# A change to a kernel

A Trainium2 kernel in raw Bass. Each change is traced through the code before it is run; then its result is given, and at the end why.

## The inputs

From the reference program:

~~~python
kernel_name = 'mk_flamingo_gated_d2_seqx_r4_b09ec0'
~~~

The reference program's inputs, by name, type and shape:

~~~text
x: float32 [32, 256, 256]
ctx_1024: float32 [32, 120, 256]
mask_BxS2_bf1: bool [32, 120]
g_xattn: float32 [2]
g_ffn: float32 [2]
L0_xattn_g_x: float32 [256]
L0_xattn_b_x: float32 [256]
L0_xattn_g_l: float32 [256]
L0_xattn_b_l: float32 [256]
L0_xattn_w_q: float32 [256, 512]
L0_xattn_w_kv: float32 [256, 1024]
L0_xattn_w_out: float32 [512, 256]
L0_xattn_g_o: float32 [256]
L0_xattn_b_o: float32 [256]
L0_ffn_Wr: float32 [256, 8]
L0_ffn_br: float32 [8]
L0_ffn_W1: float32 [8, 256, 1024]
L0_ffn_b1: float32 [8, 1024]
L0_ffn_W2: float32 [8, 1024, 256]
L0_ffn_b2: float32 [8, 256]
L1_xattn_Wq: float32 [256, 256]
L1_xattn_bq: float32 [256]
L1_xattn_Wk: float32 [256, 256]
L1_xattn_bk: float32 [256]
L1_xattn_Wv: float32 [256, 256]
L1_xattn_bv: float32 [256]
L1_xattn_Wo: float32 [256, 256]
L1_xattn_bo: float32 [256]
L1_ffn_Wr: float32 [256, 8]
L1_ffn_router_bias: float32 [8]
L1_ffn_Wg: float32 [4, 256, 128]
L1_ffn_Wu: float32 [4, 256, 128]
L1_ffn_Wd: float32 [4, 128, 256]
L1_ffn_conv_w: float32 [4, 1, 256]
L1_ffn_conv_b: float32 [256]
~~~

## The kernel

This version passes the check below. Parts that the changes do not touch are left out, as marked.

~~~python
from contextlib import ExitStack
import numpy as np
import concourse.bass as bass
from concourse import mybir
F32 = mybir.dt.float32
F32R = mybir.dt.float32r
BF16 = mybir.dt.bfloat16
U8 = mybir.dt.uint8
U16 = mybir.dt.uint16
U32 = mybir.dt.uint32
ALU = mybir.AluOpType
ACT = mybir.ActivationFunctionType
AX = mybir.AxisListType
B, S, D = 32, 256, 256
# ... lines 15 to 17 left out
QT = S // P
# ... lines 19 to 23 left out
E0, CAP = 8, max(1, int(S / 8 * 1.25))
# ... lines 25 to 33 left out
def at_least(eng, sem, value):
    if not (isinstance(value, int) and value <= 0):
        eng.wait_ge(sem, value)
def by_itself(eng, waited):
    eng.sem_inc(waited, 1)
def batches(eng, step, tail=1):
# ... lines 40 to 54 left out
        nc.tensor.matmul(bank, stationary, moving, start=True, stop=True)
# ... lines 56 to 66 left out
N_ROUTE = 11
def routing(nc, t, keep, ctx):
# ... lines 69 to 116 left out
    rT_ok, rT_out, logit_ok, count_ok, soft, le_ok, route, waited = (sem(s) for s in (
        "rT_ok", "rT_out", "logit_ok", "count_ok", "soft", "le_ok", "route", "waited"))
# ... lines 119 to 123 left out
    def rsqrt(eng, b, mean_var, mean_var_ok, n, v, v_ok, r, r_ok, scales, minus_mean=None, shift=None):
# ... lines 125 to 128 left out
        for lo, hi, rows, mul, add in scales:
            nc.gpsimd.tensor_scalar(v[0:rows, lo:hi], mean_var[0:rows, lo:hi, 1], mul, add,
                                    ALU.mult, ALU.add).then_inc(v_ok, 1)
            if shift is not None:
                nc.gpsimd.tensor_scalar(minus_mean[0:rows, lo:hi], mean_var[0:rows, lo:hi, 0], -1.0, 0.0,
                                        ALU.mult, ALU.add).then_inc(v_ok, 1)
        eng.wait_ge(v_ok, per * (b + 1))
# ... lines 136 to 145 left out
    def dispatch(eng, b, p, copies=range(QT * 2)):
        eng.wait_ge(route, N_ROUTE * (b + 1))
        eng.wait_ge(x2h_ok, QT * (b + 1))
        by_itself(eng, waited)
        for n in copies:
            nc.gpsimd.indirect_dma_start(
                out=t["slots"], out_offset=bass.IndirectOffsetOnAxis(ap=sidx[:, p, n:n + 1], axis=0),
                in_=x2h[:, p, n // 2], in_offset=None, bounds_check=E0 * SLOTS - 1,
                oob_is_err=False).then_inc(sent[p], 16)
# ... lines 155 to 161 left out
    def router_in(eng, b, bank=values):
# ... lines 163 to 185 left out
    def logits_in(eng, b, bank=values):
# ... lines 187 to 201 left out
    def choose(eng, b, part):
        if part == 0:
            at_least(eng, count_ok, b)
            eng.wait_ge(le_ok, b + 1)
        eng.wait_ge(soft, N_SOFT * b + (3, 4, 5, 6, 8, 10, 11, 13)[part])
        if part == 0:
            nc.vector.reduce_sum(lsum[:], le[:], AX.X).then_inc(soft, 1)
        elif part == 1:
            nc.vector.reciprocal(lsum[:], lsum[:]).then_inc(soft, 1)
        elif part == 2:
            nc.vector.tensor_tensor(pr[:], le[:], lsum[:].unsqueeze(2).to_broadcast([P, QT, E0]),
                                    ALU.mult).then_inc(soft, 1)
        elif part == 3:
            by_itself(eng, waited)
            for k in range(QT):
                nc.vector.max(top[:, k], pr[:, k]).then_inc(soft, 1)
        elif part == 4:
            by_itself(eng, waited)
            for k in range(QT):
                nc.vector.max_index(topi[:, k], top[:, k], pr[:, k]).then_inc(soft, 1)
        elif part == 5:
            nc.vector.tensor_copy(topf[:], topi[:, :, 0:2]).then_inc(soft, 1)
        elif part == 6:
            for k in range(QT):
                nc.vector.tensor_tensor(oh[:, k], iota_e[:].unsqueeze(1).to_broadcast([P, 2, E0]),
                                        topf[:, k].unsqueeze(2).to_broadcast([P, 2, E0]),
                                        ALU.is_equal).then_inc(soft, 1)
        else:
            nc.vector.tensor_tensor(ohs[:], oh[:, :, 0], oh[:, :, 1], ALU.add).then_inc(soft, 1)
    def counts_in(eng, b, bank=values):
        eng.wait_ge(soft, N_SOFT * (b + 1))
        eng.wait_ge(count_ok, b + 1)
        counts = bank[:, 0:QT * E0].rearrange("p (t e) -> p t e", t=QT)
        nc.vector.tensor_tensor(at_e[:], oh[:], counts.unsqueeze(2).to_broadcast([P, QT, 2, E0]),
                                ALU.mult).then_inc(route, 1)
    def place(eng, b, p, part):
        if part == 0:
            at_least(eng, sent[p], 16 * 2 * QT * (b // 2))
        eng.wait_ge(route, N_ROUTE * b + (1, 2, 4, 6, 8)[part])
        if part == 0:
            first_row = slot0[:, bass.ds(b, 1)].rearrange("p o e -> p (o e)")
            nc.vector.tensor_tensor(at_b[:].rearrange("p t k e -> p (t k) e"),
                                    oh[:].rearrange("p t k e -> p (t k) e"),
                                    first_row.unsqueeze(1).to_broadcast([P, QT * 2, E0]), ALU.mult).then_inc(route, 1)
        elif part == 1:
            nc.vector.reduce_sum(pos[:], at_e[:], AX.X).then_inc(route, 1)
            nc.vector.reduce_sum(base[:], at_b[:], AX.X).then_inc(route, 1)
        elif part == 2:
            nc.vector.tensor_scalar(kept[:], pos[:], float(CAP), None, ALU.is_lt).then_inc(route, 1)
            nc.vector.scalar_tensor_tensor(slot[:], pos[:], float(CAP - 1), base[:], ALU.min,
                                           ALU.add).then_inc(route, 1)
        elif part == 3:
            nc.vector.tensor_scalar(slot_s[:], kept[:], -float(NOWHERE), float(NOWHERE), ALU.mult,
                                    ALU.add).then_inc(route, 1)
            nc.vector.tensor_tensor(wsel[:], top[:, :, 0:2], kept[:], ALU.mult).then_inc(route, 1)
        else:
            nc.vector.tensor_tensor(sidx[:, p], slot[:].rearrange("p t k -> p (t k)"),
                                    slot_s[:].rearrange("p t k -> p (t k)"), ALU.add).then_inc(route, 1)
            nc.vector.tensor_scalar(keep["weight"][:, bass.ds(b, 1)].rearrange("p o n -> p (o n)"),
                                    wsel[:].rearrange("p t k -> p (t k)"), tgate[:, 2:3], None,
                                    ALU.mult).then_inc(route, 1)
            nc.vector.tensor_copy(keep["row"][:, bass.ds(b, 1)].rearrange("p o n -> p (o n)"),
                                  slot[:].rearrange("p t k -> p (t k)")).then_inc(route, 1)
    def router_turn(eng, b, p, bank=values):
        eng.wait_ge(x2h_ok, QT * (b + 1))
        if b == B - 1:
            eng.wait_ge(route, N_ROUTE * (b - 1) + 1)
# ... lines 269 to 273 left out
    def router_logits(eng, b, bank=values):
# ... lines 275 to 282 left out
    def router_count(eng, b, bank=values):
        eng.wait_ge(soft, N_SOFT * (b + 1))
        for i in range(QT):
            for k in range(i + 1):
                last = nc.tensor.matmul(bank[:, i * E0:(i + 1) * E0], tri[:, 0 if k == i else 1],
                                        ohs[:, k], start=k == 0, stop=k == i)
        last.then_inc(count_ok, 1)
    keep["routing"] = {
# ... lines 291 to 293 left out
        "x1_out": x1_out, "soft": soft, "route": route, "x2h_ok": x2h_ok, "logit_ok": logit_ok,
        "store": store, "rsqrt": rsqrt, "norm1": norm1, "norm2": norm2, "dispatch": dispatch,
        "x1_standardise": x1_standardise, "router_in": router_in, "router_exp": router_exp, "out_norm": out_norm,
        "x1_stat": x1_stat, "logits_in": logits_in, "logits_shift": logits_shift, "choose": choose,
        "counts_in": counts_in, "place": place, "router_turn": router_turn, "router_logits": router_logits,
        "router_count": router_count, "rT_out": rT_out,
    }
def attend(nc, t, keep):
    ctx = ExitStack()
    with ctx:
# ... lines 304 to 314 left out
        small_in, att_lo, mv1_ok, y1_ok, xb_ok, x1_ok, x1_out, soft, route, x2h_ok, logit_ok = (r[n] for n in (
            "small_in", "att_lo", "mv1_ok", "y1_ok", "xb_ok", "x1_ok", "x1_out", "soft", "route", "x2h_ok", "logit_ok"))
        sent = keep["sent"]
        store, rsqrt, norm1, norm2, dispatch = (r[n] for n in ("store", "rsqrt", "norm1", "norm2", "dispatch"))
        x1_standardise, router_in, router_exp = (r[n] for n in ("x1_standardise", "router_in", "router_exp"))
        out_norm, x1_stat, logits_in, logits_shift, choose, counts_in, place = (r[n] for n in (
            "out_norm", "x1_stat", "logits_in", "logits_shift", "choose", "counts_in", "place"))
        router_turn, router_logits, router_count = (r[n] for n in ("router_turn", "router_logits", "router_count"))
# ... lines 323 to 362 left out
        bank_a, bank_b = values, pb("a_work", [P, 512])
# ... lines 364 to 380 left out
        k_made, k_hi, q_made, q_hi, v_made, v_ok = (sem("a_" + s) for s in (
            "k_made", "k_hi", "q_made", "q_hi", "v_made", "v_ok"))
# ... lines 383 to 394 left out
        def live(b, last=B):
            return not isinstance(b, int) or 0 <= b < last
        def here(b):
            return live(b, B - 1)
        def routed(b):
            return live(b, B - 2)
# ... lines 401 to 406 left out
        def _(eng):
# ... lines 408 to 457 left out
                eng.dma_start(xr[:, p], t["x"][bass.ds(b, 1)].rearrange("o (k p) d -> p (o k) d", p=P)) \
                    .then_inc(xr_in[p], 16)
            def spread_shares(b, m):
                done = KI * b + m
                eng.wait_ge(rden_ok, done + 1)
                for g in range(0, P, 32):
                    eng.dma_start(t["shares"][m, :, g:g + 32], rden_rows[g:g + 2 * QT, m % 2]).then_inc(share_out, 16)
                eng.wait_ge(share_out, 64 * (done + 1))
                at_least(eng, att_ok, done - KI + 1)
                for a in range(2):
                    eng.dma_start(share[64 * a:64 * a + 64, m],
                                  t["shares"][m, QT * a:QT * (a + 1)].rearrange("i q -> (i q)").partition_broadcast(64)) \
                        .then_inc(share_in[m], 16)
            def step(s, p):
                if live(s - 1):
                    load_residual(s - 1, 1 - p)
                if here(s - 4):
                    store(eng, s - 4, p)
                if live(s - 2):
                    spread_shares(s - 2, 1)
                    spread_shares(s - 2, 2)
                    spread_shares(s - 2, 3)
                if live(s + 2):
                    load(s + 2, p)
                if live(s - 1):
                    spread_shares(s - 1, 0)
                if isinstance(s, int) and s < N_CLEAR // 2:
                    clear_slots(2 * s)
                    clear_slots(2 * s + 1)
                if isinstance(s, int) and s == N_CLEAR // 2:
                    load_w1()
                if isinstance(s, int) and s == B:
                    load_rows(0)
                    load_rows(1)
            all_steps(eng, step)
            eng.wait_ge(x1_out[0], 16 * (B // 2))
            eng.wait_ge(x1_out[1], 16 * (B // 2 - 1))
            for n in range(2):
                eng.wait_ge(keep["rows_in"][n], 16)
                eng.wait_ge(keep["w2_loaded"][n], 16)
        @block.gpsimd
        def _(eng):
            nc.gpsimd.memset(zeros[:], 0.0).then_inc(zero_ok, 1)
            nc.gpsimd.memset(minus_half[:], -0.5).then_inc(const_g, 1)
            nc.gpsimd.memset(var[:], 1.0).then_inc(const_g, 1)
            nc.gpsimd.memset(nm[:], 0.0).then_inc(const_g, 1)
            eng.wait_ge(const_g, 3)
            def norm0(b):
                at_least(eng, xh_ok, 3 * b)
                rsqrt(eng, b, mv, mv_ok, 3, var, var_ok, rs, rs_ok,
                      ((0, 2, P, 1.0 + EPS, EPS * EPS), (2, 3, C, 1.0, EPS)), nm, sh)
            def residual(b, p):
                eng.wait_ge(xr_in[p], 16 * (b // 2 + 1))
                if isinstance(b, int) and b == 0:
                    eng.wait_ge(const_ok, N_CONST)
                at_least(eng, x1_ok, QT * b)
                nc.gpsimd.tensor_tensor(xb[:], xr[:, p], bo[:].unsqueeze(1).to_broadcast([P, QT, D]),
                                        ALU.add).then_inc(xb_ok, 1)
            def step(s, p):
                q = 1 - p
                if isinstance(s, int) and s == 4:
                    eng.wait_ge(zeroed, 16 * N_CLEAR)
# ... lines 520 to 532 stand in the diff
            for p in range(2):
                eng.wait_ge(sent[p], 16 * 2 * QT * (B // 2 - 1))
        @block.scalar
        def _(eng):
            eng.dma_start(cn[0:C, 0], t["ctx"][0]).then_inc(cn_in[0], 16)
            eng.dma_start(ident[:], t["ident"]).then_inc(first_in, 16)
            for i, name in enumerate(("g_l", "b_l", "g_x", "b_x")):
                eng.dma_start(aff[:, i], t[name]).then_inc(first_in, 16)
            eng.wait_ge(w_in[0], 16)
            nc.scalar.activation(wq[:, 0], stage_q, ACT.Copy).then_inc(w_high, 1)
            eng.wait_ge(w_in[1], 16)
            nc.scalar.activation(wkv[:, 0, :, 0:INNER], stage_kv[:, :, 0:INNER], ACT.Copy).then_inc(w_high, 1)
            eng.wait_ge(first_in, 16 * N_FIRST)
            def standardise(b, p):
                eng.wait_ge(rs_ok, 2 * (b + 1))
                at_least(eng, xT_ok, b)
                at_least(eng, cT_ok, b)
                for k in range(QT):
                    nc.scalar.activation(xh[:, k], xn[:, p, k], ACT.Identity, scale=rs[:, k:k + 1],
                                         bias=sh[:, k:k + 1]).then_inc(xh_ok, 1)
                nc.scalar.activation(xh[0:C, 2], cn[0:C, p], ACT.Identity, scale=rs[0:C, 2:3],
                                     bias=sh[0:C, 2:3]).then_inc(xh_ok, 1)
            def affine_x(b):
                eng.wait_ge(xT_ok, b + 1)
                at_least(eng, kvin_lo, 2 * b - 1)
                for k in range(KD):
                    nc.scalar.activation(kvin[:, k, C:NKV], bank_a[:, k * S:(k + 1) * S], ACT.Identity,
                                         bias=aff[:, 1, k:k + 1], scale=aff[:, 0, k:k + 1]).then_inc(kvx_ok, 1)
            def affine_c(b):
                eng.wait_ge(cT_ok, b + 1)
                at_least(eng, kvin_lo, 2 * b)
                for k in range(KD):
                    nc.scalar.activation(kvin[:, k, 0:C], bank_b[:, k * C:(k + 1) * C], ACT.Identity,
                                         bias=aff[:, 3, k:k + 1], scale=aff[:, 2, k:k + 1]).then_inc(kvc_ok, 1)
            def kvin_high(b, p, part):
                lo, hi, made = ((C, NKV, kvx_ok), (0, C, kvc_ok))[part]
                eng.wait_ge(made, KD * (b + 1))
                at_least(eng, k_made, KI * (b - 1))
                at_least(eng, q_made, 2 * (b - 1))
                at_least(eng, v_made, 3 * (b - 1))
                nc.scalar.activation(kvin2[:, p, 0, :, lo:hi], kvin[:, :, lo:hi], ACT.Copy).then_inc(kvin_hi, 1)
            def k_high(b, p, m):
                eng.wait_ge(k_made, KI * b + m + 1)
                for a in range(2):
                    at_least(eng, score_ok[a], NG * (b - 1))
                nc.scalar.activation(kT[:, p, m], (bank_b if m < 2 else bank_a)[:, 0:NKV], ACT.Copy).then_inc(k_hi, 1)
            def q_high(b, p, i):
                eng.wait_ge(q_made, 2 * b + 2 - i)
                for a in range(2):
                    at_least(eng, score_ok[a], NG * (b - 1))
                nc.scalar.activation(qT[:, p, 2 * i:2 * i + 2], bank_a[:].rearrange("p (m s) -> p m s", m=2),
                                     ACT.Copy, scale=DH ** -0.5).then_inc(q_hi, 1)
            def v_out(b, p, j):
                eng.wait_ge(v_made, 3 * b + 3 - j)
                at_least(eng, pv_made, KI * (b - 1))
                rows = C if j == 2 else P
                nc.scalar.activation(vo[0:rows, p, j].rearrange("p m a d -> p (m a d)"),
                                     bank_b[0:rows], ACT.Copy).then_inc(v_ok, 1)
            def exps(b, u, a):
                eng.wait_ge(nmax_ok[a], NG * b + u + 1)
                at_least(eng, rden_ok, KI * b + u // 2 - 1)
                nc.scalar.activation(prob[:, u % 4, a], prob[:, u % 4, a], ACT.Exp,
                                     bias=nmax[:, u % 4, a:a + 1], scale=-1.0,
                                     accum_out=den[:, u % 4, a:a + 1]).then_inc(exp_ok[a], 1)
            def turned_out(b, u, a):
                eng.wait_ge(turned_ok[a], NG * b + u + 1)
                at_least(eng, pv_made, KI * b + u // 2 - 1)
                nc.scalar.activation(probT[:, u // 2 % 2, a, :, u % 2 * P:(u % 2 + 1) * P], turned_keys[a], ACT.Copy) \
                    .then_inc(prob_ok[a], 1)
# ... lines 602 to 608 left out
            def step(s, p):
# ... lines 610 to 616 left out
                if live(s - 2):
                    turned_out(s - 2, 1, 0)
# ... lines 619 to 624 left out
                if live(s - 2):
# ... lines 626 to 629 left out
                    turned_out(s - 2, 2, 0)
                    exps(s - 2, 6, 0)
                    exps(s - 2, 6, 1)
                    turned_out(s - 2, 3, 0)
# ... lines 634 to 640 left out
                if live(s - 2):
                    turned_out(s - 2, 4, 0)
# ... lines 643 to 649 left out
                if live(s - 2):
                    turned_out(s - 2, 5, 0)
                    att_high(s - 2, 1)
                if here(s - 3):
# ... lines 654 to 662 left out
                if live(s - 2):
                    turned_out(s - 2, 6, 0)
                if here(s - 3):
                    router_in(eng, s - 3, bank_b)
# ... lines 667 to 675 left out
                if live(s - 2):
                    turned_out(s - 2, 7, 0)
# ... lines 678 to 683 left out
                if here(s - 3):
# ... lines 685 to 687 left out
                if live(s - 1):
                    turned_out(s - 1, 0, 0)
# ... lines 690 to 696 left out
        def _(eng):
# ... lines 698 to 735 left out
                nc.vector.reciprocal(rden[:, m % 2, 0:2 * QT].rearrange("p (a i) -> p i a", i=QT),
                                     den[:, m % 2 * 2:m % 2 * 2 + 2]).then_inc(rden_made, 1)
                eng.wait_ge(rden_made, KI * b + m + 1)
                nc.vector.transpose(rden_rows[:, m % 2], rden[:, m % 2]).then_inc(rden_ok, 1)
            def turned_out(b, u, a):
                eng.wait_ge(turned_ok[a], NG * b + u + 1)
                at_least(eng, pv_made, KI * b + u // 2 - 1)
                nc.vector.tensor_copy(probT[:, u // 2 % 2, a, :, u % 2 * P:(u % 2 + 1) * P], turned_keys[a]) \
                    .then_inc(prob_ok[a], 1)
            def attended(b, m):
                eng.wait_ge(pv_made, KI * b + m + 1)
                eng.wait_ge(share_in[m], 32 * (b + 1))
                at_least(eng, att_lo, KI * (b - 1) + m + 1)
                nc.vector.tensor_tensor(att[:, m], (bank_a if m == 1 else bank_b)[:, 0:S], share[:, m],
                                        ALU.mult).then_inc(att_ok, 1)
            def att_low(b, m):
                eng.wait_ge(att_hi, KI * b + m + 1)
                nc.vector.tensor_tensor(att2[:, 1, m], att[:, m], att2[:, 0, m].bitcast(F32),
                                        ALU.subtract).then_inc(att_lo, 1)
            def out_stat(b):
                eng.wait_ge(out_ok, b + 1)
                for k in range(QT):
                    nc.vector.bn_stats(stats1[:, k], bank_a[:, k * D:(k + 1) * D]).then_inc(stats1_ok, 1)
                eng.wait_ge(stats1_ok, QT * (b + 1))
                by_itself(eng, waited)
                for k in range(QT):
                    nc.vector.bn_aggr(mv1[:, k], stats1[:, k]).then_inc(mv1_ok, 1)
            def out_centre(b):
                eng.wait_ge(mv1_ok, QT * (b + 1))
                for k in range(QT):
                    nc.vector.scalar_tensor_tensor(y1[:, k], bank_a[:, k * D:(k + 1) * D], mv1[:, k, 0:1], go[:],
                                                   ALU.subtract, ALU.mult).then_inc(y1_ok, 1)
            def w1_lower(n):
                eng.wait_ge(keep["w_high"], n + 1)
                nc.vector.tensor_tensor(keep["w1"][:, 1, n], stage_kv[:, n], keep["w1"][:, 0, n].bitcast(F32),
                                        ALU.subtract).then_inc(keep["w_low"], 1)
            def weights_lower(n, both, whole):
                eng.wait_ge(w_high, n + 1)
                nc.vector.tensor_tensor(both[:, 1], whole, both[:, 0].bitcast(F32), ALU.subtract) \
                    .then_inc(w_low, 1)
            for a in range(2):
                nc.vector.memset(turned[a][:], 0.0).then_inc(const_ok, 1)
            nc.vector.memset(mask_row[:, :, C:NKV], 0.0).then_inc(const_ok, 1)
            nc.vector.memset(rden[:], 1.0).then_inc(rden_set, 1)
            def step(s, p):
                q = 1 - p
                if isinstance(s, int) and s == 1:
                    weights_lower(0, wq[:], stage_q)
                    weights_lower(1, wkv[:, :, :, 0:INNER], stage_kv[:, :, 0:INNER])
                    weights_lower(2, wkv[:, :, :, INNER:], stage_kv[:, :, INNER:])
                    kvin_low(0, 0, 0)
                    kvin_low(0, 0, 1)
                if isinstance(s, int) and s == 2:
                    eng.wait_ge(small_in, 16 * N_SMALL)
                    eng.wait_ge(gate_ok, 1)
                    nc.vector.tensor_scalar(go[:], go[:], tgate[:, 0:1], None, ALU.mult).then_inc(const_ok, 1)
                    nc.vector.tensor_scalar(bo[:], bo[:], tgate[:, 0:1], None, ALU.mult).then_inc(const_ok, 1)
                    nc.vector.tensor_copy(keep["gate"][:], tgate[:]).then_inc(const_ok, 1)
                if isinstance(s, int) and s == 3:
                    weights_lower(3, wo[:], stage_o)
                if live(s - 3):
                    attended(s - 3, 3)
# ... lines 798 to 848 stand in the diff
                    out_norm(eng, s - 3, q)
                if live(s):
                    stat(s, p)
                if live(s - 2):
# ... lines 853 to 874 stand in the diff
                if live(s - 2):
                    att_low(s - 2, 1)
                if live(s - 1):
                    row_max(s - 1, q, 1, 1)
                if live(s - 2):
                    over_sum(s - 2, 3)
                    turned_out(s - 2, 6, 1)
                if isinstance(s, int) and s == B + 1:
                    w1_lower(0)
                if live(s - 1):
                    row_max(s - 1, q, 2, 0)
                    row_max(s - 1, q, 2, 1)
                if live(s - 2):
# ... lines 888 to 893 stand in the diff
                    row_max(s - 1, q, 3, 0)
                if live(s - 2):
                    att_low(s - 2, 2)
                if live(s - 1):
                    row_max(s - 1, q, 3, 1)
                if here(s - 3):
                    logits_shift(eng, s - 3)
                if live(s - 1):
                    over_sum(s - 1, 0)
                    turned_out(s - 1, 0, 1)
                    row_max(s - 1, q, 4, 0)
                    row_max(s - 1, q, 4, 1)
            all_steps(eng, step)
        @block.tensor
        def _(eng):
            def turn_x(b):
# ... lines 910 to 915 stand in the diff
                                                   xh[:, i, k * P:(k + 1) * P], ident[:])
                last.then_inc(xT_ok, 1)
            def turn_c(b):
                eng.wait_ge(xh_ok, 3 * (b + 1))
                at_least(eng, v_ok, 3 * (b - 1) + 2)
                for k in range(KD):
                    last = nc.tensor.transpose(bank_b[:, k * C:(k + 1) * C],
                                               xh[0:C, 2, k * P:(k + 1) * P], ident[0:C, 0:C])
                last.then_inc(cT_ok, 1)
            def project_k(b, p, m):
                if m == 0:
                    eng.wait_ge(kvin_lo, 2 * (b + 1))
                    at_least(eng, att_ok, KI * (b - 1) + 1)
                elif m == 1:
                    eng.wait_ge(k_hi, KI * b + 1)
                elif m == 2:
                    eng.wait_ge(q_hi, 2 * (b + 1))
                    at_least(eng, att_ok, KI * (b - 1) + 2)
                elif b < B - 1:
# ... lines 935 to 940 stand in the diff
            def project_q(b, p, i):
                if i == 1:
                    eng.wait_ge(kvin_lo, 2 * (b + 1) - 1)
                    at_least(eng, k_hi, KI * b)
                    at_least(eng, y1_ok, QT * (b - 1))
                else:
                    eng.wait_ge(q_hi, 2 * b + 1)
                for m in range(2):
                    cols = slice((2 * i + m) * P, (2 * i + m + 1) * P)
                    last = split_product(nc, bank_a[:, m * S:(m + 1) * S], lambda a, k: wq[:, a, k, cols],
                                         lambda a, k: kvin2[:, p, a, k, C:NKV], KD)
                last.then_inc(q_made, 1)
            def project_v(b, p, j):
                if j == 2:
                    eng.wait_ge(k_hi, KI * b + 2)
                    if b == 0:
                        eng.wait_ge(w_low, 3)
                elif j == 1:
                    eng.wait_ge(v_ok, 3 * b + 1)
                    at_least(eng, att_ok, KI * (b - 1) + 3)
                elif b == 0:
                    eng.wait_ge(kvc_ok, KD * 2)
                else:
                    eng.wait_ge(att_ok, KI * b)
                _, lo, hi = VALUE_ROWS[j]
                split_product(nc, bank_b[0:hi - lo, :], lambda a, k: kvin2[:, p, a, k, lo:hi],
                              lambda a, k: wkv[:, a, k, INNER:], KD).then_inc(v_made, 1)
            def scores(b, p, u):
                m, i = u // 2, u % 2
                if i == 0:
                    eng.wait_ge(k_hi, KI * b + m + 1)
                    eng.wait_ge(q_hi, 2 * (b + 1))
                for a in range(2):
                    at_least(eng, nmax_ok[a], NG * b + u - 1)
                for a in range(2):
                    rows = slice(64 * a, 64 * a + 64)
                    nc.tensor.matmul(score[SCORE_AT[u][a]][:, 0:NKV], qT[rows, p, m, i * P:(i + 1) * P],
                                     kT[rows, p, m], start=True, stop=True).then_inc(score_ok[a], 1)
            def turn_prob(b, u):
                for a in range(2):
                    eng.wait_ge(exp_ok[a], NG * b + u + 1)
                    at_least(eng, prob_ok[a], NG * b + u)
                    for j, lo, hi in VALUE_ROWS:
                        last = nc.tensor.transpose(turned_keys[a][0:hi - lo, j], prob[:, u % 4, a, lo:hi], ident[:])
                    last.then_inc(turned_ok[a], 1)
            def times_v(b, p, m):
                for a in range(2):
# ... lines 988 to 994 stand in the diff
                    eng.wait_ge(y1_ok, QT * b)
                elif m == 2 and b == 0:
                    eng.wait_ge(v_ok, 3 * (b + 1) + 1)
                elif m == 2 and b < B:
                    eng.wait_ge(r["rT_out"], b)
                elif m == 3 and b < B - 2:
                    eng.wait_ge(kvc_ok, KD * (b + 3))
                elif m == 3 and b == B - 2:
                    eng.wait_ge(v_ok, 3 * (b + 1) + 2)
                elif m == 3:
                    eng.wait_ge(att_ok, KI * b + 3)
                out = bank_a if m == 1 else bank_b
                for j, lo, hi in VALUE_ROWS:
                    for a in range(2):
                        last = nc.tensor.matmul(out[64 * a:64 * a + 64, 0:S], vo[0:hi - lo, p, j, m, a],
                                                probT[0:hi - lo, m % 2, a, j], start=j == 0, stop=j == 2)
                last.then_inc(pv_made, 1)
            def output(b):
                if b == 0:
# ... lines 1014 to 1019 stand in the diff
                for i in range(QT):
                    for k in range(KI):
                        last = split_product(nc, bank_a[:, i * D:(i + 1) * D],
                                             lambda a, _: att2[:, a, k, i * P:(i + 1) * P],
                                             lambda a, _: wo[:, a, k], 1, start=k == 0, stop=k == KI - 1)
                last.then_inc(out_ok, 1)
            def step(s, p):
                q = 1 - p
                if s == 0:
                    eng.wait_ge(zero_ok, 1)
                    keep_busy(nc, score[3][:], zeros[:, 0:P], zeros[:], 8)
                    eng.wait_ge(first_in, 16 * N_FIRST)
                if s == 1:
                    keep_busy(nc, score[3][:], zeros[:, 0:P], zeros[:], 2)
                    eng.wait_ge(w_low, 2)
                    eng.wait_ge(const_ok, 2)
                if live(s - 2):
                    turn_prob(s - 2, 1)
                    project_k(s - 2, p, 3)
                    project_v(s - 2, p, 0)
                if live(s - 3):
# ... lines 1041 to 1049 stand in the diff
                    times_v(s - 2, p, 0)
                    if s == B + 1:
                        eng.wait_ge(y1_ok, QT * (B - 1))
                        keep_busy(nc, bank_a[:, 0:P], ident[:], ident[:], 7)
                    turn_prob(s - 2, 3)
                    if s == B + 1:
                        keep_busy(nc, bank_a[:, 0:P], ident[:], ident[:], 20)
                if live(s - 1):
                    project_q(s - 1, q, 1)
                    project_k(s - 1, q, 0)
                if live(s - 2):
                    turn_prob(s - 2, 4)
                if live(s - 1):
                    project_q(s - 1, q, 0)
                    project_k(s - 1, q, 1)
                    scores(s - 1, q, 0)
                    scores(s - 1, q, 1)
                if live(s - 2):
                    times_v(s - 2, p, 1)
                    turn_prob(s - 2, 5)
                if live(s - 1):
                    project_v(s - 1, q, 2)
                    project_k(s - 1, q, 2)
                if live(s - 2):
                    turn_prob(s - 2, 6)
                if here(s - 3):
                    if s == B + 1:
                        eng.wait_ge(att_ok, KI * (s - 2) + 1)
                    else:
                        eng.wait_ge(v_ok, 3 * (s - 1) + 1)
                    router_turn(eng, s - 3, q, bank_b)
                if live(s - 1):
                    scores(s - 1, q, 2)
                    scores(s - 1, q, 3)
                if live(s - 2):
                    times_v(s - 2, p, 2)
                if here(s - 3):
                    if s == B + 1:
                        eng.wait_ge(att_ok, KI * (s - 2) + 2)
# ... lines 1089 to 1094 stand in the diff
                    project_v(s - 1, q, 1)
                if live(s):
                    turn_x(s)
                if live(s - 1):
                    turn_prob(s - 1, 0)
                if live(s):
                    turn_c(s)
                if live(s - 1):
                    scores(s - 1, q, 4)
                    scores(s - 1, q, 5)
                if live(s - 2):
                    times_v(s - 2, p, 3)
            all_steps(eng, step)
            keep_busy(nc, bank_b[:, 0:P], ident[:], ident[:], 8)
N_FIRST = 5
N_SMALL = 9
N_CONST = 6
CH = 2 * P
NC = SLOTS // CH
PIECES = 4
FIRST_ROWS_DONE = (E0 - 1) * NC + 1
LATE = (("WqT", KD * D), ("WkT", KD * D), ("WvT", KD * D), ("WoT", KD * D),
        ("Wg", EM * KD * P), ("Wu", EM * KD * P), ("Wd", EM * D), ("Wr1", KD * E1))
LATE_AT = {name: sum(size for _, size in LATE[:n]) for n, (name, _) in enumerate(LATE)}
LATE_SIZE = sum(size for _, size in LATE)
SPLIT_SIZE = 2 * EM * KD * P
def experts(nc, t, keep):
    ctx = ExitStack()
    with ctx:
        def sb(name, shape, dt=F32):
            return ctx.enter_context(nc.sbuf_tensor(name, shape, dt))
        def pb(name, shape):
            return ctx.enter_context(nc.psum_tensor(name, shape, F32))
        sems = []
        def sem(name):
            sems.append(ctx.enter_context(nc.semaphore(name)))
            return sems[-1]
        w1_in = keep["w1_in"]
        w2_in = keep["w2_in"]
        w1 = [keep["w1"], sb("e_w1", [P, 2, KD, HID], F32R)]
        w2 = sb("e_w2", [P, 2, 2, KH, D], F32R)
        b1, b2, rows = keep["b1"], keep["b2"], keep["rows"]
        ident = keep["ident"]
        early, r = keep["early"], keep["routing"]
        rowsT = sb("e_rowsT", [P, 2, 2, KD, CH], F32R)
        hidden = sb("e_hidden", [P, KH, CH])
        hidden2 = sb("e_hidden2", [P, 2, 2, KH, CH], F32R)
        y = sb("e_y", [P, 2, 2, D])
        turned = pb("e_turned", [P, KD * CH])
        first = pb("e_first", [P, 4, 512])
        second = [pb(f"e_second{i}", [P, 2, D]) for i in range(2)]
        w_in = [sem(f"e_w_in{i}") for i in range(KD)] + keep["w2_loaded"]
        waited = sem("e_waited")
        w_high, w_low, rows_in = keep["w_high"], keep["w_low"], keep["rows_in"]
        turned_ok, rows_high, rows_low = sem("e_turned_ok"), sem("e_rows_high"), sem("e_rows_low")
        first_ok, relu_ok, hid_high, hid_low = (sem("e_" + s) for s in
                                                ("first_ok", "relu_ok", "hid_high", "hid_low"))
        second_ok, y_ok = sem("e_second_ok"), sem("e_y_ok")
        y_out = [sem(f"e_y_out{i}") for i in range(2)]
        late, late2 = keep["late"], keep["late2"]
        late_in, late_high, late_low = keep["late_in"], keep["late_high"], keep["late_low"]
        def late_piece(n):
# ... lines 1157 to 1221 left out
        def _(eng):
            r["norm1"](eng, B - 1)
            r["norm2"](eng, B - 1)
            r["dispatch"](eng, B - 2, 0)
            r["dispatch"](eng, B - 1, 1)
# ... lines 1227 to 1279 left out
        def _(eng):
# ... lines 1281 to 1301 left out
            r["counts_in"](eng, B - 2)
# ... lines 1303 to 1306 left out
            for part in range(5):
                r["place"](eng, B - 2, 0, part)
# ... lines 1309 to 1315 left out
            def step(g, e, p, c, q, left):
                if isinstance(g, int) and g == 1:
                    r["counts_in"](eng, B - 1)
                    for part in range(5):
                        r["place"](eng, B - 1, 1, part)
# ... lines 1321 to 1326 left out
                if isinstance(g, int) and g == 0:
                    for part in range(8):
                        r["choose"](eng, B - 1, part)
# ... lines 1330 to 1344 left out
        def _(eng):
# ... lines 1346 to 1374 left out
            r["router_count"](eng, B - 2)
# ... lines 1376 to 1379 left out
            def step(g, e, p, c, q, left):
# ... lines 1381 to 1392 left out
                if isinstance(g, int) and g == 0:
                    r["router_count"](eng, B - 1)
# ... lines 1395 to 1452 left out
    def gather(eng, b, p, rows=E0 * SLOTS):
# ... lines 1454 to 1506 left out
    early.update(gather=gather, norm3=norm3, load=load, load_x1=load_x1, load_ctx=load_ctx, scale_bias=scale_bias,
                 combine=combine, stat3=stat3, combine_ready=combine_ready, combine_first=combine_first,
                 combine_second=combine_second, stat3_row=stat3_row, stat3_sum=stat3_sum)
def finish(nc, t, keep):
    ctx = ExitStack()
    with ctx:
# ... lines 1513 to 1577 left out
        cT_ok, v_made, v_ok, k_made, kmax_ok, kshift_ok, ke_ok, kr_ok, kT_made, kp_ok, cx_made, cx_ok = (
            sem("f_" + s) for s in ("cT_ok", "v_made", "v_ok", "k_made", "kmax_ok", "kshift_ok", "ke_ok",
# ... lines 1580 to 1583 left out
        x4_made, x4T_high, x4T_low, x4p_ok, logit_made, re_ok, route = (
            sem("f_" + s) for s in ("x4_made", "x4T_high", "x4T_low", "x4p_ok", "logit_made", "re_ok", "route"))
# ... lines 1586 to 1595 left out
        N_ROUTE = 15
# ... lines 1597 to 1619 left out
        def live(b, last=B):
            return not isinstance(b, int) or 0 <= b < last
# ... lines 1622 to 1641 left out
        def _(eng):
# ... lines 1643 to 1663 left out
            def shares(b, p):
                eng.wait_ge(route, N_ROUTE * (b + 1))
# ... lines 1666 to 1696 left out
        def _(eng):
# ... lines 1698 to 1765 left out
            def router_exp(b):
                eng.wait_ge(logit_made, b + 1)
                at_least(eng, route, N_ROUTE * b)
# ... lines 1769 to 1809 left out
        def _(eng):
            def weigh(b, p, i):
                eng.wait_ge(hs_ok[i], b + 1)
                eng.wait_ge(up_made[i], b + 1)
                eng.wait_ge(route, N_ROUTE * (b + 1))
# ... lines 1815 to 1828 left out
            def values_out(b):
                eng.wait_ge(v_made, b + 1)
                at_least(eng, cx_made, b)
                nc.vector.tensor_tensor(v[:], bank_c[0:C, 0:D], bv[0:C], ALU.add).then_inc(v_ok, 1)
# ... lines 1833 to 1894 left out
            def route_and_combine(b, p, c, cp):
                combining, low = live(c), live(b - 1)
                done = 0
                def chain(instruction):
                    nonlocal done
                    done += 1
                    instruction.then_inc(route, 1)
                def wait_chain():
                    eng.wait_ge(route, N_ROUTE * b + done)
# ... lines 1904 to 1956 left out
                assert done == N_ROUTE
# ... lines 1958 to 2008 left out
        def _(eng):
# ... lines 2010 to 2047 left out
            def keys(b):
                eng.wait_ge(cT_ok, b + 1)
                eng.wait_ge(v_ok, b + 1)
# ... lines 2051 to 2151 left out
def build(nc, t):
    with ExitStack() as ctx:
# ... lines 2154 to 2163 left out
        keep["bank"] = ctx.enter_context(nc.psum_tensor("keep_bank", [P, 512], F32))
# ... lines 2165 to 2237 left out
~~~

## The check

Each version is built for the chip and then run in the instruction-level simulator with its race detector on. The run must end, and the outputs must be finite and agree with the reference within bounds. A version can fail by a data race, a semaphore race, a deadlock, NaN or inf, wrong values, a read of memory that it has not written, or a refusal by the build. The simulator fills memory that was never written with NaN and refuses most reads of bytes that still belong to an earlier tile.

## Change 1, to the kernel above

~~~diff
--- before.py
+++ after.py
@@ -520,13 +520,11 @@
                 if here(s - 3):
                     norm1(eng, s - 3)
                 if routed(s - 5):
-                    dispatch(eng, s - 5, q, range(QT, QT * 2))
+                    dispatch(eng, s - 5, q)
                 if live(s):
                     norm0(s)
                 if here(s - 3):
                     norm2(eng, s - 3)
-                if routed(s - 4):
-                    dispatch(eng, s - 4, p, range(QT))
                 if live(s - 2):
                     residual(s - 2, p)
             all_steps(eng, step)
@@ -798,51 +796,63 @@
                 if live(s - 2):
                     turned_out(s - 2, 1, 1)
                     row_max(s - 2, p, 5, 0)
-                if here(s - 4):
-                    choose(eng, s - 4, 0)
+                if routed(s - 5):
+                    place(eng, s - 5, q, 0)
                 if live(s - 3):
                     att_low(s - 3, 3)
-                if here(s - 4):
-                    choose(eng, s - 4, 1)
+                if routed(s - 5):
+                    place(eng, s - 5, q, 1)
                 if live(s - 2):
                     row_max(s - 2, p, 5, 1)
+                if routed(s - 5):
+                    place(eng, s - 5, q, 2)
                 if isinstance(s, int) and s == B + 2:
                     w1_lower(1)
-                if here(s - 4):
-                    choose(eng, s - 4, 2)
                 if live(s - 1):
                     mask_line(s - 1, q)
-                if here(s - 4):
-                    choose(eng, s - 4, 3)
+                if routed(s - 5):
+                    place(eng, s - 5, q, 3)
                 if live(s - 2):
                     over_sum(s - 2, 1)
-                if here(s - 4):
-                    choose(eng, s - 4, 4)
+                if routed(s - 5):
+                    place(eng, s - 5, q, 4)
                 if live(s - 1) and not (isinstance(s, int) and s == 1):
                     kvin_low(s - 1, q, 0)
                 if here(s - 4):
-                    choose(eng, s - 4, 5)
+                    choose(eng, s - 4, 0)
                 if live(s - 1) and not (isinstance(s, int) and s == 1):
                     kvin_low(s - 1, q, 1)
                 if here(s - 4):
-                    choose(eng, s - 4, 6)
+                    choose(eng, s - 4, 1)
                 if live(s - 3):
                     out_stat(s - 3)
                 if here(s - 4):
-                    choose(eng, s - 4, 7)
+                    choose(eng, s - 4, 2)
                 if live(s - 2):
                     turned_out(s - 2, 2, 1)
+                if here(s - 4):
+                    choose(eng, s - 4, 3)
                 if live(s - 3):
                     out_centre(s - 3)
-                if routed(s - 4):
-                    counts_in(eng, s - 4, bank_b)
                 if live(s - 2):
                     row_max(s - 2, p, 6, 0)
+                if here(s - 4):
+                    choose(eng, s - 4, 4)
+                if live(s - 2):
                     row_max(s - 2, p, 6, 1)
                     over_sum(s - 2, 2)
+                if here(s - 4):
+                    choose(eng, s - 4, 5)
+                if live(s - 2):
+                    turned_out(s - 2, 3, 1)
                     attended(s - 2, 0)
-                    turned_out(s - 2, 3, 1)
+                if here(s - 4):
+                    choose(eng, s - 4, 6)
+                if live(s - 2):
                     row_max(s - 2, p, 7, 0)
+                if here(s - 4):
+                    choose(eng, s - 4, 7)
+                if live(s - 2):
                     att_low(s - 2, 0)
                     row_max(s - 2, p, 7, 1)
                 if here(s - 3):
@@ -853,22 +863,11 @@
                     turned_out(s - 2, 4, 1)
                 if here(s - 3):
                     x1_stat(eng, s - 3, q)
-                if routed(s - 4):
-                    place(eng, s - 4, p, 0)
                 if live(s - 1):
                     row_max(s - 1, q, 0, 0)
-                if routed(s - 4):
-                    place(eng, s - 4, p, 1)
-                    place(eng, s - 4, p, 2)
-                if live(s - 1):
                     row_max(s - 1, q, 0, 1)
-                if routed(s - 4):
-                    place(eng, s - 4, p, 3)
                 if live(s - 2):
                     attended(s - 2, 1)
-                if routed(s - 4):
-                    place(eng, s - 4, p, 4)
-                if live(s - 2):
                     turned_out(s - 2, 5, 1)
                 if live(s - 1):
                     row_max(s - 1, q, 1, 0)
@@ -888,6 +887,8 @@
                     attended(s - 2, 2)
                 if here(s - 3):
                     logits_in(eng, s - 3, bank_a)
+                if routed(s - 4):
+                    counts_in(eng, s - 4, bank_a[:, QT * E0:])
                 if live(s - 2):
                     turned_out(s - 2, 7, 1)
                 if live(s - 1):
@@ -910,6 +911,7 @@
                 eng.wait_ge(xh_ok, 3 * (b + 1))
                 at_least(eng, k_hi, KI * (b - 1) + 3)
                 at_least(eng, soft, N_SOFT * (b - 3) + 1)
+                at_least(eng, route, N_ROUTE * (b - 4) + 1)
                 for k in range(KD):
                     for i in range(QT):
                         last = nc.tensor.transpose(bank_a[:, k * S + i * P:k * S + (i + 1) * P],
@@ -935,6 +937,7 @@
                     eng.wait_ge(kvx_ok, KD * (b + 2))
                 else:
                     eng.wait_ge(soft, N_SOFT * (b - 2) + 1)
+                    eng.wait_ge(route, N_ROUTE * (b - 3) + 1)
                 cols = slice(m * P, (m + 1) * P)
                 split_product(nc, (bank_b if m < 2 else bank_a)[:, 0:NKV], lambda a, k: wkv[:, a, k, cols],
                               lambda a, k: kvin2[:, p, a, k, :], KD).then_inc(k_made, 1)
@@ -988,7 +991,6 @@
                     eng.wait_ge(prob_ok[a], NG * b + 2 * m + 2)
                 if m == 0:
                     eng.wait_ge(v_ok, 3 * (b + 1))
-                    at_least(eng, route, N_ROUTE * (b - 2) + 1)
                 elif m == 1 and b < B - 1:
                     eng.wait_ge(q_hi, 2 * (b + 2))
                 elif m == 1:
@@ -1014,6 +1016,7 @@
                     eng.wait_ge(w_low, 4)
                 if b == B - 1:
                     eng.wait_ge(soft, N_SOFT * (b - 1) + 1)
+                    eng.wait_ge(route, N_ROUTE * (b - 2) + 1)
                 else:
                     eng.wait_ge(k_hi, KI * (b + 2))
                 eng.wait_ge(att_lo, KI * (b + 1))
@@ -1041,9 +1044,6 @@
                     output(s - 3)
                 if live(s - 2):
                     turn_prob(s - 2, 2)
-                if routed(s - 4):
-                    eng.wait_ge(v_ok, 3 * (s - 1))
-                    router_count(eng, s - 4, bank_b)
                 if live(s - 2):
                     scores(s - 2, p, 6)
                     scores(s - 2, p, 7)
@@ -1089,6 +1089,8 @@
                     else:
                         eng.wait_ge(k_hi, KI * (s - 1) + 3)
                     router_logits(eng, s - 3, bank_a)
+                if routed(s - 4):
+                    router_count(eng, s - 4, bank_a[:, QT * E0:])
                 if live(s - 2):
                     turn_prob(s - 2, 7)
                 if live(s - 1):
~~~

### Trace

1. The hunks, in order.
- GpSimd: `dispatch(s-5)` issues all four copies at once; the early half at `s-4` goes. Touches `sidx`, `x2h`, `sent`, `route`.
- VectorE, first half of the step: `place(s-5, q, 0..4)` moves in, `choose(s-4, 0..7)` moves later, `counts_in(..., bank_b)` goes. Touches `oh`, `top`, `at_b`, `soft`, `route`.
- VectorE: `place(s-4, p, ...)` is removed from the middle.
- VectorE: `counts_in(s-4)` reads `bank_a[:, QT*E0:]` after `logits_in(s-3, bank_a)`.
- TensorE: `turn_x`, `project_k` (last batch), `output` (last batch) gain `route` waits; `times_v` m=0 loses one.
- TensorE: `router_count` moves from `bank_b` to columns 16..31 of `bank_a`, directly after `router_logits(s-3, bank_a)`; the wait `v_ok >= 3*(s-1)` goes.

2. Counts. S=256 and P=128 give QT=2, E0=8, so QT*E0=16. `route` per batch: 1+1+2+2+2+3 = 11 = N_ROUTE. `choose` part 7 waits for 13 and adds one, so N_SOFT is 14. Parts 0..7 add 1,1,1,2,2,1,2,1 = 11, so three increments come earlier; `choose` part 0 waits for 3. The lines giving those three are left out.

3. Order of `route` increments. `counts_in(b)` is at the end of step b+4, `place(b)` at the start of step b+5. For b=0: 1, then place waits 1,2,4,6,8 and reaches 11; `counts_in(1)` later in step 5 makes 12. `routed` covers b=0..29; `place(29)` runs at s=34, where `live(s-3)` also has work for b=31. All increments come from VectorE in this order, so each value has one meaning.

4. Order of `soft` increments. `choose(b)` ends in step b+4 before `logits_in(b+1)` in the same step, as the last `choose` part sits above `out_norm`. For b=0, 14 is reached, then batch 1 starts from 14. The count stays monotone per batch.

5. Do `oh` and `top` survive until the late `place`? `place(b)` part 0 reads `oh`, part 3 reads `top`. `choose(b+1)` part 3 rewrites `top` later in the same step and part 6 rewrites `oh`. Part 4 of `place` waits `route >= 11b+8`, which includes the `wsel` read of `top` and the `at_b` read of `oh`; it is issued before any `choose(b+1)` part. The final three instructions read neither buffer. Closed by that wait.

6. `dispatch` parity and `sent`. At step s, q is the parity of s-5, the same q passed to `place`. `place(b)` part 0 waits `sent[p] >= 64*(b//2)`: for b=2, 64, the four copies of batch 0, issued at GpSimd step 5 after `route >= 11`, made in VectorE step 5. No cycle from b=2 at step 7. In GpSimd step s, `dispatch(s-5)` follows `norm1(s-3)`; if `norm1` needs `out_stat(s-3)`, VectorE has passed `place` by then. The guard on rewriting `x2h[:, p]` is left out.

7. Removed wait in `times_v` m=0. It protected `bank_b` from being overwritten before `counts_in` read it. `counts_in` no longer reads `bank_b` in `attend`, and `v_ok >= 3*(b+1)` remains for the last reader `v_out`. Closed.

8. Can `router_count(s-4)` start? It waits `soft >= 14*(s-3)`, the end of `choose(s-4)`, now placed after `attended(s-2,0)`, `turned_out(s-2,3,1)` and `row_max(s-2,p,7,0)`. Their producers `times_v(s-2,0)`, `turn_prob(s-2,3)` and `scores(s-2,7)` precede it on TensorE. `counts_in` waits `count_ok`, and the later VectorE work `turned_out(s-2,7,1)` needs `turn_prob(s-2,7)`, issued after `router_count`. `turn_x(s)` waits `route >= 11*(s-4)+1`, that is `counts_in(s-4)`, which needs nothing later on TensorE. At s=4: 1. No deadlock shows here.

9. Next writers of `bank_a` after `counts_in`. Steps up to 31: `turn_x(s)`, closed by the new wait. Step 32 has no `turn_x`; the next writer is `project_k(31, 3)` at s=33, which waits `11*28+1`, `counts_in(28)` of step 32. After step 33 the next writer is `output(31)` at s=34, waiting `11*29+1`. All three values match.

10. The new writer against readers of `bank_a`. `bank_a` is `values`, used as `bank_a[:, k*S:(k+1)*S]` with S=256 and k up to 1, so 512 fp32 columns, one 2 KiB bank. On TensorE:
`router_logits(eng, s - 3, bank_a)` then `router_count(eng, s - 4, bank_a[:, QT * E0:])`.
On VectorE: `logits_in(eng, s - 3, bank_a)` then `counts_in`.
The bodies of `router_logits` and `logits_in` are left out. The arguments show that `logits_in` takes `bank_a`, and the offset 16 shows the columns are disjoint. Does anything order the read of the logits against the count matmuls? `router_count` has one wait, `soft >= N_SOFT*(b+1)` with b=s-4. At s=4 that is 14, met by `choose(0,7)` in the first half of VectorE step 4, before `logits_in(1)`. To be after the logits read it needs `14*(s-3)+1`, the value `turn_x` waits for: `N_SOFT*(b-3)+1` with b=s, 15 at s=4. That wait comes only later, in `turn_x`.

11. The other direction. `logits_in(1)` does not follow the count matmuls either: `count_ok` is waited for in `counts_in`, issued after `logits_in`. `choose` part 0 waits `count_ok >= b`, only the previous batch. So once `router_logits` completes, VectorE reads the bank while TensorE issues three matmuls into it (i=0: k=0; i=1: k=0,1), each writing 128 partitions, all four quadrants. The Trainium skill, "PSUM — Partial Sum Buffer", states that two engines on one bank and quadrant collide even at disjoint columns, and that guards go by bank, not address. The pair is unordered at s=4 and at every step to s=33, where b=29 and logits of batch 30 meet.

12. Written bits. `start=k == 0` clears the bank's bits, not data, so the logits in columns 0..15 keep their values. Group i=0 is a single matmul, finished before group i=1 starts. Matmuls complete in program order by the same page. Counts are correct if no collision occurs. Both operands stay legal: PSUM output, one PSUM input to `tensor_tensor`.

13. Tail in `experts`. `router_count(B-2)` and `counts_in(B-2)` use the default bank; `route` enters at 330 and `place(30)` waits 331. Unchanged in number.

14. Weighing. Counts, parities and the three new `route` waits hold, and no cycle was found. The one open fault is the TensorE write of columns 16..31 of `bank_a` against the VectorE read in `logits_in`, with no semaphore in either direction, first met at step 4. It is a property of the waits, present on every schedule. The forecast is a PSUM bank conflict reported as a data race.

Verdict before the run: it fails with a data race (chance of passing: 17 in 100).

### Result

The version failed with a data race.

~~~text
PsumBankConflict: PSUM bank conflict (core 0): DVE READ(keep_bank) and the earlier PE WRITE(keep_bank) both use PSUM bank 0, partitions 0-31, and nothing orders them: the earlier instruction is PE instruction #607 and engine DVE is only synchronized with PE instructions through #604.
Prior Instruction I-15744 :  PE Matmult out=[dt.float32@keep_bank_set+24:[[512, 128], [1, 8]]] in=[dt.bfloat16@r_ohs_set+8:[[16, 128], [1, 8]], dt.bfloat16@r_tri_set:[[256, 128], [1, 128]]] start_tensor_calc=False stop_tensor_calc=True tile_size=(128, 128) tile_position=(0, 0)  update:S[r_count_ok]++1
Current Instruction I-8195 : DVE TensorTensor wait:S[r_logit_ok]>=2 out=[dt.float32@r_lg_set:[[16, 128], [1, 16]]] in=[dt.float32@keep_bank_set:[[512, 128], [1, 16]], dt.float32@r_br_set:[[8, 128], [0, 2], [1, 8]]] op=AluOpType.add  update:S[r_soft]++1
~~~

## Trying a fix

Steps 10 and 11 name this fault. PE #607 is the last count matmul, into columns 24..31 of `keep_bank` for batch 0; the DVE read, `logit_ok` >= 2, is `logits_in(1)` at step 4. `router_count` must wait for that read's `soft` increment, 15.

~~~diff
--- before.py
+++ after.py
@@ -1090,8 +1090,9 @@
                         eng.wait_ge(k_hi, KI * (s - 1) + 3)
                     router_logits(eng, s - 3, bank_a)
+                if live(s - 2):
+                    turn_prob(s - 2, 7)
                 if routed(s - 4):
+                    eng.wait_ge(soft, N_SOFT * (s - 3) + 1)
                     router_count(eng, s - 4, bank_a[:, QT * E0:])
-                if live(s - 2):
-                    turn_prob(s - 2, 7)
                 if live(s - 1):
                     project_v(s - 1, q, 1)
~~~

The wait, 15 at step 4 and 14*30+1 at step 33, puts every count write after its step's logits read, and `count_ok` orders the counts' read. `turn_prob(s - 2, 7)` goes first, so it is not held behind the new wait. `logits_in` needs nothing later on TensorE in the printed order. A left-out wait or a second hidden fault could still fail the run, but a pass is likely. Chance of passing: 83 in 100.

The patched version passed the check.

The pass bears out the cause, in the simulator only; the patched version was not run on a chip. The patch cures the fault: count matmuls now follow the logits read. It gives up issuing them before that read. "must wait" is too strong: `logits_in` could instead wait for `count_ok` >= s - 3 (not run). Moving `turn_prob(s - 2, 7)` first was not tested alone, so its need is not proven.

## Why change 1 failed

The rule comes from the Trainium skill, "PSUM — Partial Sum Buffer": two engines on one bank and quadrant collide even at disjoint columns. Before the change the counts went to `bank_b` and the logits to `bank_a`, so this pair shared no bank.

By that page, a run on the chip in which the two overlap can end with status 1004 and wrong data in the read (not run).

The trace in hindsight. The trace's forecast was right, and steps 10 and 11 decided it. Step 10 inferred the logits read from arguments, since the bodies of `logits_in` and `router_logits` are left out; the message settles it, with a VectorE read of columns 0..15 that increments `r_soft`. Steps 2 and 6 rested on left-out lines (the three early `soft` increments, the `x2h` guard); the patched version keeps that code and passes the simulator check. The trace named no second fault, and the run showed none.

To carry over. When a matmul output moves into spare columns of a PSUM bank that another engine uses, check every read and write by another engine in the same bank and quadrant, not only the reader of the new columns. A wait, a chain of waits or a draining barrier must order each of them before the new matmuls or after them.
